# A change to a kernel

A Trainium2 kernel in raw Bass. Each change is traced through the code before it is run; then its result is given, and at the end why.

## The inputs

The reference program's inputs, by name, type and shape:

~~~text
x: float32 [8, 100, 256]
ctx_2048: float32 [8, 1444, 256]
mask_1xSxS2_ff0: float32 [1, 100, 1444]
g_xattn: float32 [2]
g_ffn: float32 [2]
L0_xattn_Wq: float32 [256, 2048]
L0_xattn_bq: float32 [2048]
L0_xattn_Wk: float32 [256, 512]
L0_xattn_bk: float32 [512]
L0_xattn_Wv: float32 [256, 512]
L0_xattn_bv: float32 [512]
L0_xattn_Wo: float32 [2048, 256]
L0_xattn_qn_w: float32 [128]
L0_xattn_kn_w: float32 [128]
L0_ffn_gate_weight: float32 [8, 256]
L0_ffn_wi: float32 [8, 256, 1024]
L0_ffn_wo: float32 [8, 1024, 256]
L1_xattn_Wq: float32 [256, 256]
L1_xattn_bq: float32 [256]
L1_xattn_Wkv: float32 [256, 512]
L1_xattn_bkv: float32 [512]
L1_xattn_Wp: float32 [256, 256]
L1_xattn_bp: float32 [256]
L1_ffn_Wr: float32 [8, 256]
L1_ffn_Wg: float32 [8, 176, 256]
L1_ffn_Wu: float32 [8, 176, 256]
L1_ffn_Wd: float32 [8, 256, 176]
L1_ffn_Wsg: float32 [352, 256]
L1_ffn_Wsu: float32 [352, 256]
L1_ffn_Wsd: float32 [256, 352]
~~~

## The kernel

This version passes the check below. Parts that the changes do not touch are left out, as marked.

~~~python
from contextlib import ExitStack
import itertools
import numpy as np
import concourse.bass as bass
from concourse import mybir
F32 = mybir.dt.float32
BF16 = mybir.dt.bfloat16
I16 = mybir.dt.int16
I32 = mybir.dt.int32
ALU = mybir.AluOpType
ACT = mybir.ActivationFunctionType
AX = mybir.AxisListType
P = 128
BANK = 512
B = 8
S = 100
T = B * S
NT = -(-T // P)
TR = T - (NT - 1) * P
SE = 1444
D = 256
DC = D // P
# ... lines 23 to 26 left out
class Space:
# ... lines 28 to 34 left out
    def sb(self, name, shape, dt=F32):
        return self.ctx.enter_context(self.nc.sbuf_tensor(f"{self.stage}_{name}", shape, dt))
    def ps(self, name, shape, dt=F32):
        return self.ctx.enter_context(self.nc.psum_tensor(f"{self.stage}_{name}", shape, dt))
    def sem(self, name):
        self.sems.append(self.nc.alloc_semaphore(f"{self.stage}_{name}"))
        return self.sems[-1]
class Chain:
    def __init__(self, eng, sem, base=0):
        self.eng, self.sem, self.base, self.n = eng, sem, base, 0
# ... lines 45 to 51 left out
def token_tiles(ap):
    full = ap[0:(NT - 1) * P, :].rearrange("(n p) d -> p n d", p=P)
    return full, ap[(NT - 1) * P:T, :]
def constants(nc, ident, ones):
    with ExitStack() as ctx:
        sp = Space(nc, ctx, "const")
# ... lines 58 to 60 left out
        def _(pool):
            pool.memset(ident[:, :], 0.0).then_inc(zeroed, 1)
            pool.wait_ge(zeroed, 1)
            pool.affine_select(out=ident[:, :], in_=ident[:, :], compare_op=ALU.not_equal, fill=1.0, base=0,
                               pattern=[[-1, P]], channel_multiplier=1).then_inc(made, 1)
            pool.memset(ones[:, :], 1.0).then_inc(made, 1)
def layer_norm(nc, stage, ident, x_src, add_src, gate, x_dst, xnT, xrow=None):
    with ExitStack() as ctx:
        sp = Space(nc, ctx, stage)
# ... lines 70 to 72 left out
        add = sp.sb("add", [P, NT, D]) if add_src is not None else None
# ... lines 74 to 76 left out
        loaded, cleared, tanhed, summed = (sp.sem(n) for n in ("loaded", "cleared", "tanhed", "summed"))
        dve_own, sqrted, normed, turned, evac, stored, var_ready = (
# ... lines 79 to 139 left out
        def _(pe):
# ... lines 141 to 143 left out
            for j in range(4):
                c, n0 = j // 2, 4 * (j % 2)
                tiles = range(n0, min(n0 + 4, NT))
                for n in tiles:
                    rows = P if n < NT - 1 else TR
                    at = (n - n0) * P
# ... lines 150 to 153 left out
KC = -(-SE // P)
KR = SE - (KC - 1) * P
SOFT = float(HD) ** -0.5
def attention0(nc, ident, ones, xnT, ctxT, maskT, Wq, bq, Wk, bkT, Wv, bvT, Wo, qn_w, kn_w, out):
    G = NH // NKV
    W = G * S
    NSLOT = B * NKV
    THIRD = KC // 3
# ... lines 162 to 165 left out
    ORDER = (1, 2, 0)
    rows_of = lambda c: P if c < KC - 1 else KR
    rows_in = lambda n: P if n < NT - 1 else TR
    with ExitStack() as ctx:
        sp = Space(nc, ctx, "a0")
# ... lines 171 to 195 left out
        acc = sp.sb("acc", [P, W])
# ... lines 197 to 206 left out
        bank = [psum[:, i, :] for i in range(8)]
        OB, MB = bank[6], bank[7]
# ... lines 209 to 261 left out
        def _(pe):
# ... lines 263 to 282 left out
            def project_keys(s, turns):
                b, g = divmod(s, NKV)
                for m in turns:
                    i = ORDER[m]
                    at, w = parts[i]
# ... lines 288 to 406 left out
        def _(dve):
# ... lines 408 to 411 left out
            def shift_queries(n):
                r = rows_in(n)
                for j in range(4):
# ... lines 415 to 417 left out
                    at = slice(j * BANK, (j + 1) * BANK)
# ... lines 419 to 480 left out
            def subtract(s):
# ... lines 482 to 485 left out
                for i in range(3):
                    at = slice(THIRD * i, THIRD * (i + 1))
# ... lines 488 to 526 left out
        def _(act):
            act.wait_ge(set_up, 2)
            def square_queries(n):
                r = rows_in(n)
                for j in range(4):
                    at = slice(j * BANK, (j + 1) * BANK)
# ... lines 533 to 550 left out
            def keys(s, m):
                g = s % NKV
                i = ORDER[m]
                at, w = parts[i]
# ... lines 555 to 560 left out
            def values(s, j):
# ... lines 562 to 564 left out
                if j < 2:
                    act.copy(V[:, s % 2, 4 * j:4 * j + 4, :].rearrange("p c d -> p (c d)"), bank[j][:, :]).then_inc(v_done, 1)
                else:
                    act.copy(V[:, s % 2, 8:11, :].rearrange("p c d -> p (c d)"), bank[2][:, 0:3 * HD])
                    act.copy(V[0:KR, s % 2, 11, :], bank[2][0:KR, 3 * HD:4 * HD]).then_inc(v_done, 1)
# ... lines 570 to 576 left out
            def exponential(s, i):
                at = slice(THIRD * i, THIRD * (i + 1))
                act.wait_ge(sub_done, 3 * s + i + 1)
                act.activation(pT[:, at, :], pT[:, at, :], ACT.Exp).then_inc(exp_done, 1)
            def copy_sum(s):
# ... lines 582 to 584 left out
                act.copy(total[:, :], bank[5][:, 0:W]).then_inc(sum_copied, 1)
# ... lines 586 to 607 left out
def route(own, pe_logits, exped, logits, gate, small, top, E, index_weight):
    dve = own.eng
    G, work, prob_ = gate[:, 0], gate[:, 1], gate[:, 2]
    masks = [gate[:, 3 + i] for i in range(top)]
# ... lines 612 to 617 left out
    dve.nop().then_inc(exped[0], 1)
# ... lines 619 to 631 left out
def moe0(nc, ident, ones, xnT, xrow, gateT, wi, wo, out):
    HC = I0 // P
    W4 = 4 * CAP
    NS = 4
    with ExitStack() as ctx:
        sp = Space(nc, ctx, "m0")
        gw = sp.sb("gw", [P, DC, E0])
        before = sp.sb("before", [P, P])
        slot_no = sp.sb("slot_no", [P, CAP])
        index_weight = sp.sb("index_weight", [P, NT, E0])
        gate = sp.sb("gate", [P, 4, NT, E0])
# ... lines 643 to 653 left out
        bank = [psum[:, i, :] for i in range(8)]
# ... lines 655 to 657 left out
        (set_up, loaded, logits_ready, to_exp, exp_done, own_, masked, ranked, spread, xd_ready, xd_evac,
         dt_ready, dt_evac, h_ready, gelu_done, e_ready, e_evac, ans_ready, ans_evac, stored,
         pool_own) = (sp.sem(n) for n in names)
        w_in = [sp.sem(f"w_in{j}") for j in range(NS)]
        block = ctx.enter_context(nc.Block())
        logits = bank[0][:, 0:NT * E0].rearrange("p (n e) -> p n e", n=NT)
        ranks = bank[1][:, 0:NT * E0].rearrange("p (n e) -> p n e", n=NT)
        @block.gpsimd
        def _(pool):
            pool.memset(before[:, :], 1.0).then_inc(pool_own, 1)
            pool.iota(slot_no[:, :], [[1, CAP]], 0, 0, allow_small_or_imprecise_dtypes=True).then_inc(set_up, 1)
            pool.iota(index_weight[:, :, :], [[0, NT], [-1, E0]], E0, 0,
                      allow_small_or_imprecise_dtypes=True).then_inc(set_up, 1)
            pool.memset(gate[:, 0], 0.0).then_inc(set_up, 1)
            pool.wait_ge(pool_own, 1)
            pool.affine_select(out=before[:, :], in_=before[:, :], compare_op=ALU.is_gt, fill=0.0, base=0,
                               pattern=[[1, P]], channel_multiplier=-1).then_inc(set_up, 1)
        @block.sync
        def _(sync):
            sync.dma_start(gw[:, :, :], gateT.rearrange("(c p) e -> p c e", p=P)).then_inc(loaded, 16)
            for i in range(0, E0 // NS):
                for j in range(NS):
                    sync.wait_ge(e_ready, NS * i + j + 1)
                    sync.dma_start(wi_t[:, j, :, :],
                                   wi[NS * i + j].rearrange("(c p) n -> p c n", p=P)).then_inc(w_in[j], 16)
                    sync.dma_start(wo_t[:, j, :, :],
                                   wo[NS * i + j].rearrange("(c p) n -> p c n", p=P)).then_inc(w_in[j], 16)
            full, rest = token_tiles(out)
            sync.wait_ge(ans_evac, NT)
            sync.dma_start(full, ans[:, 0:NT - 1, :]).then_inc(stored, 16)
            sync.dma_start(rest, ans[0:TR, NT - 1, :]).then_inc(stored, 16)
            sync.wait_ge(stored, 32)
        @block.vector
        def _(dve):
            own = Chain(dve, own_)
            dve.wait_ge(set_up, 4)
            prob_, masks = route(own, logits_ready, (to_exp, exp_done), logits, gate, small, 1, E0,
                                 index_weight[:, :, :])
            mask = masks[0]
            dve.nop().then_inc(masked, 1)
# ... lines 698 to 709 left out
            for n in range(NT):
                dve.tensor_tensor(disp[:, n, :, :], slot_is[:, n, :].unsqueeze(1).to_broadcast([P, E0, CAP]),
                                  kept[:, n, :].unsqueeze(2).to_broadcast([P, E0, CAP]),
                                  ALU.mult).then_inc(spread, 1)
            for j in range(4):
                k, half = j // 2, j % 2
# ... lines 716 to 718 left out
            for e in range(E0):
                for half in range(2):
                    w = min(4, NT - 4 * half)
                    cols = min(w * P, T - 4 * P * half)
                    dve.wait_ge(dt_ready, 2 * e + half + 1)
                    dve.tensor_copy(dispT[:, e, 4 * P * half:4 * P * half + cols],
                                    bank[6 + half][0:CAP, 0:cols]).then_inc(dt_evac, 1)
# ... lines 726 to 730 left out
            for n in range(NT):
                dve.wait_ge(ans_ready, n + 1)
                dve.tensor_scalar(ans[:, n, :], bank[n % 2][:, 0:D], small[:, 4, n:n + 1], None,
                                  ALU.mult).then_inc(ans_evac, 1)
        @block.scalar
        def _(act):
            act.wait_ge(to_exp, 1)
            act.activation(gate[:, 2], gate[:, 2], ACT.Exp).then_inc(exp_done, 1)
            for i in range(0, E0 // 2):
                for j in range(2):
                    if j == 0:
                        act.wait_ge(e_ready, NS + 2 * i)
                    for half in range(2):
                        act.wait_ge(h_ready, 4 * i + 2 * j + half + 1)
                        act.activation(hid[:, j, 4 * half:4 * half + 4, :].rearrange("p c s -> p (c s)"),
                                       bank[half + 2 * j][:, 0:W4], ACT.Gelu).then_inc(gelu_done, 1)
        @block.tensor
        def _(pe):
            pe.nop().then_inc(e_ready, NS)
            pe.wait_ge(loaded, 16)
            for n in range(NT):
                rows = P if n < NT - 1 else TR
                for k in range(DC):
                    mm = pe.matmul(logits[0:rows, n, :], xnT[:, k, n * P:n * P + rows], gw[:, k, :],
                                   start=(k == 0), stop=(k == DC - 1))
            mm.then_inc(logits_ready, 1)
            pe.wait_ge(masked, 1)
            pe.wait_ge(set_up, 4)
            for n in range(NT):
                for m in range(n + 1):
                    mm = pe.matmul(ranks[:, n, :], before[:, :] if m == n else ones[:, :], gate[:, 3, m, :],
# ... lines 762 to 764 left out
            for j in range(4):
                k, half = j // 2, j % 2
                for n in range(NT):
                    rows = P if n < NT - 1 else TR
                    mm = pe.matmul(bank[2 + j][:, 0:W4], xrow[0:rows, n, k * P:(k + 1) * P],
                                   disp[0:rows, n, 4 * half:4 * half + 4, :].rearrange("p e c -> p (e c)"),
                                   start=(n == 0), stop=(n == NT - 1))
                mm.then_inc(xd_ready, 1)
            for e in range(E0):
                for half in range(2):
                    if e:
                        pe.wait_ge(dt_evac, 2 * (e - 1) + half + 1)
                    for m in range(min(4, NT - 4 * half)):
                        n = 4 * half + m
                        rows = P if n < NT - 1 else TR
                        mm = pe.transpose(bank[6 + half][0:CAP, m * P:m * P + rows], disp[0:rows, n, e, :],
                                          ident[0:rows, 0:rows])
                    mm.then_inc(dt_ready, 1)
            pe.wait_ge(xd_evac, 4)
            def pair(ii, i, p):
                for j in range(2):
                    pe.wait_ge(w_in[2 * p + j], 32 * (ii + 1))
                    for half in range(2):
                        pe.wait_ge(gelu_done, 4 * i)
                        for c in range(4):
                            for k in range(DC):
                                mm = pe.matmul(bank[half + 2 * j][:, c * CAP:(c + 1) * CAP],
                                               wi_t[:, 2 * p + j, k, (4 * half + c) * P:(4 * half + c + 1) * P],
                                               xd[:, k, bass.ds(2 * i + j, 1), :].rearrange("p a c -> p (a c)"),
                                               start=(k == 0), stop=(k == DC - 1))
                        mm.then_inc(h_ready, 1)
                for j in range(2):
                    pe.wait_ge(gelu_done, 4 * i + 2 * j + 2)
                    pe.wait_ge(e_evac, 2 * i)
                    for c in range(HC):
                        mm = pe.matmul(bank[4 + j][0:CAP, 0:D], hid[:, j, c, :], wo_t[:, 2 * p + j, c, :],
                                       start=(c == 0), stop=(c == HC - 1))
                    mm.then_inc(e_ready, 1)
            for ii in range(0, E0 // NS):
                for p in range(NS // 2):
                    pair(ii, NS // 2 * ii + p, p)
            pe.wait_ge(e_evac, E0)
            for n in range(NT):
                rows = P if n < NT - 1 else TR
                if n >= 2:
                    pe.wait_ge(ans_evac, n - 1)
                for e in range(E0):
# ... lines 812 to 945 stand in the diff
NR = 4
RK = B * SE // NR
CH = 2 * -(-RK // (2 * P))
CR = (RK - (CH - 2) * P) // 2
NM = -(-RK // BANK)
LW = RK - (NM - 1) * BANK
LN255 = float(np.log(255.0))
QT1 = T // P
NMAIN = H1 * QT1
NLEFT = H1 // 4
NTILE = NMAIN + NLEFT
def kv1(nc, ident, ones, ctxT, Wkv, bkv, k_dram, v_dram, sv_dram):
    NPAIR = CH // 2
    assert NPAIR == 2 * NM
    rows_in = lambda u: P if u < NPAIR - 1 else CR
    def keys_of(u, c):
        at = 2 * u * P
        return slice(at + c * P, at + (c + 1) * P) if u < NPAIR - 1 else slice(at + c, RK, 2)
    C = H1 * HD1
    with ExitStack() as ctx:
        sp = Space(nc, ctx, "kv")
        w = sp.sb("w", [P, DC, 2 * C])
        bias = sp.sb("bias", [P, 2 * C])
        cx = sp.sb("ctx", [P, DC, RK])
        vrow = sp.sb("vrow", [P, NR * CH, C])
        vraw = sp.sb("vraw", [P, 2, 2, C])
# ... lines 972 to 987 left out
        names = ("w_in", "cx_used", "kv_ready", "k_evac", "v_evac", "v_added", "own", "khat_done", "hi_done", "split",
                 "turned", "t_evac", "vm_ready", "vt_ready", "vd_done", "vs_ready", "stored", "id_done", "v_done", "sv_done")
        (w_in, cx_used, kv_ready, k_evac, v_evac, v_added, own_, khat_done, hi_done, split, turned, t_evac, vm_ready, vt_ready,
         vd_done, vs_ready, stored, id_done, v_done, sv_done) = (sp.sem(n) for n in names)
        passed = sp.sem("passed")
        abs_done = sp.sem("abs_done")
        cx_in = [sp.sem(f"cx_in{m}") for m in range(NM)]
        stored_k = [sp.sem(f"stored_k{i}") for i in range(2)]
        stored_v = [sp.sem(f"stored_v{i}") for i in range(2)]
        block = ctx.enter_context(nc.Block())
        width = [BANK] * (NM - 1) + [LW]
        def values_of(j):
            at = slice(j * CH, (j + 1) * CH)
            return vrow[:, at, :], vint[:, j % 2].rearrange("p h c d -> p c h d")
        @block.sync
        def _(sync):
            sync.dma_start(w[:, :, :], Wkv.rearrange("(c p) n -> p c n", p=P)).then_inc(w_in, 16)
            sync.dma_start(bias[:, :], bkv.to_broadcast([P, 2 * C])).then_inc(w_in, 16)
            def load(r, m):
                sync.wait_ge(cx_used, NM * r + m + 1)
                at = m * BANK
                sync.dma_start(cx[:, :, at:at + width[m]],
                               ctxT[:, :, bass.ds(r * RK + at, width[m])].rearrange("c p n -> p c n")
# ... lines 1011 to 1026 left out
            sync.dma_start(sv_dram.rearrange("(c p) a -> p c a", p=P), vcol[:, :, 1:2],
                           allow_slow_non_contiguous=True).then_inc(stored, 16)
            for j in range(NR):
                sync.wait_ge(v_done, j + 1)
                at = slice(j * CH, (j + 1) * CH)
                sync.dma_start(v_dram[:, :, at, :].rearrange("h p c d -> p h (c d)"),
                               vint[:, j % 2].rearrange("p h c d -> p h (c d)")).then_inc(stored_v[j % 2], 16)
            sync.wait_ge(stored, 16)
# ... lines 1035 to 1039 left out
        def _(pool):
            pool.tensor_copy(id16[:, :], ident[:, :]).then_inc(id_done, 1)
# ... lines 1042 to 1044 left out
            pool.wait_ge(w_in, 32)
# ... lines 1046 to 1054 left out
            for r in range(0, NR):
                for u in range(NPAIR):
# ... lines 1057 to 1059 left out
                    pool.tensor_tensor(v, vraw[0:n, u % 2, 0:count, :],
                                       bias[0:n, C:2 * C].unsqueeze(1).to_broadcast([n, count, C]),
                                       ALU.add).then_inc(v_added, 1)
# ... lines 1063 to 1066 left out
        def _(pe):
            pe.nop().then_inc(cx_used, NM)
            pe.wait_ge(w_in, 32)
            pe.wait_ge(id_done, 2)
            for r in range(0, NR):
# ... lines 1072 to 1081 left out
                for u in range(NPAIR):
# ... lines 1083 to 1093 left out
                    if u % 2 == 1:
                        pe.nop().then_inc(cx_used, 1)
# ... lines 1096 to 1108 left out
        def _(act):
            def out_of_psum(r, u):
# ... lines 1111 to 1115 left out
                at = (u % 2) * 2 * P
                act.copy(kT[:, m % 2, :, at:at + count * n].rearrange("p q (n c) -> p c q n", c=count),
                         tps[:, u % 2, 0:count, :, 0:n]).then_inc(t_evac, 1)
            for r in range(0, NR):
                for u in range(NPAIR):
# ... lines 1121 to 1123 left out
                    act.copy(vraw[0:n, u % 2, 0:count, :], vps[0:n, u % 2, 0:count, :]).then_inc(v_evac, 1)
# ... lines 1125 to 1133 left out
        def _(dve):
            dve.wait_ge(w_in, 32)
# ... lines 1136 to 1140 left out
            def key_range(r, last=False):
                own = Chain(dve, own_, (OWN * NPAIR) * r)
                for u in range(NPAIR):
# ... lines 1144 to 1159 left out
                    dve.tensor_tensor(by_head(kh), by_head(k_),
                                      st[:, 1, 0:H].unsqueeze(2).to_broadcast([n, H, HD1]),
                                      ALU.mult).then_inc(khat_done, 1)
# ... lines 1163 to 1176 left out
            dve.nop().then_inc(sv_done, 1)
# ... lines 1178 to 1181 left out
            dve.nop().then_inc(vd_done, 1)
            dve.wait_ge(vs_ready, 1)
            own(dve.tensor_copy(vsc[:, :], xps[:, 1, 0:C]))
            for j in range(NR):
                v, to = values_of(j)
# ... lines 1187 to 1189 left out
                dve.tensor_scalar(to, v.rearrange("p c (h d) -> p c h d", h=H1), ROUND, ROUND, ALU.add,
                                  ALU.subtract).then_inc(v_done, 1)
def q1(nc, ident, xnT, Wq, bq, q_dram, nsq_dram, nsql_dram):
    C = H1 * HD1
    scale = float(HD1) ** -0.5
    with ExitStack() as ctx:
        sp = Space(nc, ctx, "q1")
# ... lines 1197 to 1207 left out
        (w_in, q_ready, own_, rep, turned, t_evac, stored, id_done, nsq) = (
            sp.sem(n) for n in names)
        stored_q = [sp.sem(f"stored_q{i}") for i in range(2)]
        block = ctx.enter_context(nc.Block())
        rows_of = lambda n: P if n < NT - 1 else TR
# ... lines 1213 to 1231 left out
        def _(pe):
            pe.wait_ge(w_in, 32)
            for n in range(NT):
                rows = rows_of(n)
# ... lines 1236 to 1241 left out
            for q4 in range(H1 // 4):
                if q4 >= 2:
                    pe.wait_ge(t_evac, q4 - 1)
                for n in range(NT):
                    rows = rows_of(n)
# ... lines 1247 to 1258 left out
        def _(dve):
# ... lines 1260 to 1262 left out
            for n in range(NT):
                rows = rows_of(n)
# ... lines 1265 to 1282 left out
def attention1(nc, ident, q_dram, nsq_dram, nsql_dram, k_dram, v_dram, sv_dram, Wp, bp, out):
    C = H1 * HD1
    NPAIR = 6
    NB = CH // 2
    UW = (3 * BANK, RK - 3 * BANK)
    UAT = (0, 3 * BANK)
# ... lines 1289 to 1305 left out
    with ExitStack() as ctx:
        sp = Space(nc, ctx, "a1")
# ... lines 1308 to 1329 left out
        res = sc[:, 1, 0:NT * D].rearrange("p (n d) -> p n d", n=NT)
        psum = sp.ps("banks", [P, 8, BANK])
        flat = psum[:, :, :].rearrange("p b n -> p (b n)")
        OB = (6, 7)
# ... lines 1334 to 1349 left out
        def _(sync):
# ... lines 1351 to 1386 left out
            sync.dma_start(svc[:, :], sv_dram.rearrange("(c p) a -> p (c a)", p=P),
                           allow_slow_non_contiguous=True).then_inc(w_in, 16)
            for g in range(NR):
                sync.dma_start(ql[rng(g)], q_dram[:, :, QT1 * P:T].rearrange("h p t -> p h t")).then_inc(w_in, 16)
            sync.dma_start(wp[:, :, :], Wp.rearrange("(c p) n -> p c n", p=P)).then_inc(w_in, 16)
            sync.dma_start(bpb[:, :], bp.to_broadcast([P, D])).then_inc(w_in, 16)
            sync.wait_ge(set_up, 1)
# ... lines 1394 to 1404 left out
            full, rest = token_tiles(out)
            sync.wait_ge(res_done, NT)
            sync.dma_start(full, res[:, 0:NT - 1, :]).then_inc(stored, 16)
            sync.dma_start(rest, res[0:TR, NT - 1, :]).then_inc(stored, 16)
            sync.wait_ge(stored, 32)
        @block.gpsimd
        def _(pool):
            pool.memset(qb[:, 1], 0.0).then_inc(q_cleared[1], 1)
            pool.memset(pi[:, :, RK:], 0).then_inc(set_up, 1)
            for t in range(NTILE):
                for g in range(NR):
# ... lines 1416 to 1418 left out
                    pool.tensor_scalar(pt[:, g], pp[:, g].bitcast(U8).rearrange("p b (q s) -> p b s q", s=2),
                                       1.0, 0.0, ALU.mult, ALU.add).then_inc(conv_done, 1)
        @block.scalar
        def _(act):
            for t in range(NTILE):
# ... lines 1424 to 1427 left out
                for g in range(NR):
                    if t:
                        wait_apart(act, pt_in[g], 16 * t, passed)
                    act.activation(pi[:, g, 0:RK], sc[:, (NR * t + g) % NPAIR, :], ACT.Exp,
                                   bias=nb[:, t % 2:t % 2 + 1], scale=1.0,
                                   accum_out=sums[:, j % 3, order[t][2], g:g + 1]).then_inc(exp_done, 1)
        @block.vector
        def _(dve):
            dve.memset(qb[:, 0], 0.0).then_inc(q_cleared[0], 1)
            dve.wait_ge(nsq_in, 16 * 5)
            dve.tensor_scalar(sq[:, :], nsq[:, :], -1.0, None, ALU.mult).then_inc(dve_ready, 1)
# ... lines 1439 to 1442 left out
            def bias(t):
                dve.wait_ge(max_found, t + 1)
                if t >= 2:
                    dve.wait_ge(exp_done, NR * (t - 1))
                dve.tensor_scalar(nb[:, t % 2:t % 2 + 1], top[:, t % 2:t % 2 + 1], -1.0, LN255,
                                  ALU.mult, ALU.add).then_inc(bias_done, 1)
            def sum_up(j):
                dve.tensor_reduce(osc[:, 0, 0:groups[j][3]], sums[:, j % 3, 0:groups[j][3], :], AX.X, ALU.add).then_inc(o_own, 1)
# ... lines 1451 to 1453 left out
            def outputs(j):
# ... lines 1455 to 1457 left out
                if kind == "main":
                    got = psum[:, OB[j % 2], 0:QT1 * HD1].rearrange("p (t d) -> p t d", t=QT1)
                    dve.tensor_tensor(ao[:, 0:QT1, h * HD1:(h + 1) * HD1], got,
                                      osc[:, 1, :].unsqueeze(2).to_broadcast([P, QT1, HD1]), ALU.mult).then_inc(o_evac, 1)
                else:
                    for i in range(4):
                        rows, at = slice(32 * i, 32 * i + 32), (4 * h + i) * HD1
                        dve.tensor_tensor(ao[0:TR, NT - 1, at:at + HD1], psum[rows, OB[j % 2], i * HD1:(i + 1) * HD1],
                                          osc[rows, 1, 0:1].to_broadcast([TR, HD1]), ALU.mult).then_inc(o_evac, 1)
            def evacuate(t):
                j = leaves.get(t)
                for u in range(NU):
# ... lines 1470 to 1474 left out
                    dve.tensor_tensor_reduce(sc[:, (NR * t + g) % NPAIR, UAT[s]:UAT[s] + w],
                                             flat[:, s * 3 * BANK:s * 3 * BANK + w],
                                             sq[:, column[t]:column[t] + 1].to_broadcast([P, w]), 1.0, -HUGE,
                                             ALU.mult, ALU.max, mx[:, t % 2, u:u + 1]).then_inc(a_done, 1)
# ... lines 1479 to 1492 left out
            dve.wait_ge(exp_done, NR * NTILE)
# ... lines 1494 to 1496 left out
            dve.wait_ge(w_in, 16 * N_WEIGHTS)
            for j in range(4):
# ... lines 1499 to 1501 left out
                dve.tensor_scalar(aoT[:, c, n0 * P:n0 * P + w], psum[:, j, 0:w], svc[:, c:c + 1], None,
                                  ALU.mult).then_inc(aot_evac, 1)
            for n in range(NT):
                rows = P if n < NT - 1 else TR
                dve.wait_ge(res_ready, n + 1)
                dve.tensor_tensor(res[0:rows, n, :], psum[0:rows, 4 + n % 3, 0:D], bpb[0:rows, :],
                                  ALU.add).then_inc(res_done, 1)
        @block.tensor
        def _(pe):
            def keys(u):
                g, s = u // 2, u % 2
                for n in range(3):
                    at = UAT[s] + n * BANK
# ... lines 1515 to 1535 left out
            def main_values(par, qt, bank):
                at = qt * HD1
# ... lines 1538 to 1540 left out
            def weigh(what, tile, u):
                values, to = what
# ... lines 1543 to 1545 left out
                for k in range(NB):
                    blk, c = NB // 2 * s + k // 2, k % 2
                    rows = P if blk < NB - 1 else CR
# ... lines 1549 to 1552 left out
            def value_piece(k):
# ... lines 1554 to 1558 left out
                if kind == "main":
                    weigh(main_values(h % 2, qt, OB[j % 2]), t, u)
                else:
                    if u == 0:
                        pe.wait_ge(vl_in, 16 * NR * (h + 1))
                    weigh(left_values(OB[j % 2]), t, u)
            for t in range(NTILE):
# ... lines 1566 to 1570 left out
                else:
                    pe.wait_ge(w_in, 16 * N_WEIGHTS)
# ... lines 1573 to 1580 left out
            for j in range(4):
                c, n0 = j // 2, 4 * (j % 2)
                for n in range(n0, min(n0 + 4, NT)):
                    rows = P if n < NT - 1 else TR
                    at = (n - n0) * P
                    mm = pe.transpose(psum[:, j, at:at + rows], ao[0:rows, n, c * P:(c + 1) * P], ident[0:rows, 0:rows])
                mm.then_inc(aot_ready, 1)
            pe.wait_ge(aot_evac, 4)
            for n in range(NT):
                rows = P if n < NT - 1 else TR
                if n >= 3:
                    pe.wait_ge(res_done, n - 2)
                for c in range(DC):
                    mm = pe.matmul(psum[0:rows, 4 + n % 3, 0:D], aoT[:, c, n * P:n * P + rows], wp[:, c, :],
                                   start=(c == 0), stop=(c == DC - 1))
                mm.then_inc(res_ready, 1)
def build_program(nc, a, out):
    def dram(name, shape, dt=F32):
        return nc.dram_tensor(name, shape, dt, kind="Internal").ap()
    xa, xb, xc = (dram(f"x_{n}", (T, D)) for n in "abc")
    add0, add1, add2, add3 = (dram(f"add_{n}", (T, D)) for n in range(4))
    q_dram = dram("q_int", (H1, 2 * HD1, T), F16)
    nsq_dram, nsql_dram = dram("q_scale", (P, NMAIN)), dram("q_scale_last", (TR, H1))
    k_dram = dram("k_split", (H1, P, RK), F16)
    v_dram = dram("v_int", (H1, P, NR * CH, HD1), BF16)
    sv_dram = dram("v_scale", (H1 * HD1, 1))
    with ExitStack() as ctx:
        sp = Space(nc, ctx, "all")
        ident, ones, xnT = sp.sb("ident", [P, P]), sp.sb("ones", [P, P]), sp.sb("xnT", [P, DC, T])
        constants(nc, ident, ones)
        layer_norm(nc, "ln0", ident, a["x"], None, None, None, xnT)
        attention0(nc, ident, ones, xnT, a["ctxT"], a["maskT"], a["Wq0"], a["bq0"], a["Wk0"], a["bk0T"], a["Wv0"],
                   a["bv0T"], a["Wo0"], a["qn_w"], a["kn_w"], add0.rearrange("(b s) d -> b s d", b=B))
        with nc.sbuf_tensor("all_xrow", [P, NT, D], F32) as xrow:
            layer_norm(nc, "ln1", ident, a["x"], add0, a["g_xattn"][0:1, 0:1], xa, xnT, xrow)
            moe0(nc, ident, ones, xnT, xrow, a["gateT0"], a["wi0"], a["wo0"], add1)
        layer_norm(nc, "ln2", ident, xa, add1, a["g_ffn"][0:1, 0:1], xb, xnT)
        kv1(nc, ident, ones, a["ctxT"], a["Wkv1"], a["bkv1"], k_dram, v_dram, sv_dram)
# ... lines 1619 to 1634 stand in the diff
        "maskT": i["mask_1xSxS2_ff0"].reshape(S, SE).T,
        "g_xattn": row(i["g_xattn"]), "g_ffn": row(i["g_ffn"]),
        "Wq0": i["L0_xattn_Wq"], "bq0": row(i["L0_xattn_bq"]), "Wk0": i["L0_xattn_Wk"], "bk0T": i["L0_xattn_bk"].reshape(NKV, HD).T,
        "Wv0": i["L0_xattn_Wv"], "bv0T": i["L0_xattn_bv"].reshape(NKV, HD).T, "Wo0": i["L0_xattn_Wo"],
        "qn_w": col(i["L0_xattn_qn_w"]), "kn_w": col(i["L0_xattn_kn_w"]),
        "gateT0": i["L0_ffn_gate_weight"].T, "wi0": i["L0_ffn_wi"], "wo0": i["L0_ffn_wo"],
        "Wq1": i["L1_xattn_Wq"], "bq1": row(i["L1_xattn_bq"]), "Wkv1": i["L1_xattn_Wkv"],
        "bkv1": row(i["L1_xattn_bkv"]), "Wp1": i["L1_xattn_Wp"], "bp1": row(i["L1_xattn_bp"]),
        "gateT1": i["L1_ffn_Wr"].T, "Wgu1": gate_up, "Wd1": down,
    }
def kernel(**inputs):
    import concourse.bacc as bacc
    from concourse.bass_utils import run_bass_kernel_spmd
    arrays = {n: np.ascontiguousarray(v) for n, v in lay_out({k: np.asarray(v) for k, v in inputs.items()}).items()}
    nc = bacc.Bacc("TRN2", target_bir_lowering=False, num_devices=1)
    args = {n: nc.dram_tensor(f"in_{n}", v.shape, mybir.dt.from_np(v.dtype), kind="ExternalInput").ap()
            for n, v in arrays.items()}
    out = nc.dram_tensor("out", (T, D), F32, kind="ExternalOutput").ap()
    build_program(nc, args, out)
    r = run_bass_kernel_spmd(nc, [{f"in_{n}": v for n, v in arrays.items()}], core_ids=[0])
    return r.results[0]["out"].reshape(B, S, D)
~~~

## The check

Each version is built for the chip and then run in the instruction-level simulator with its race detector on. The run must end, and the outputs must be finite and agree with the reference within bounds. A version can fail by a data race, a semaphore race, a deadlock, NaN or inf, wrong values, a read of memory that it has not written, or a refusal by the build. The simulator fills memory that was never written with NaN and refuses most reads of bytes that still belong to an earlier tile.

## Change 1, to the kernel above

~~~diff
--- before.py
+++ after.py
@@ -812,134 +812,158 @@
                     mm = pe.matmul(bank[n % 2][0:rows, 0:D], dispT[:, e, n * P:n * P + rows], eo[:, e, :],
                                    start=(e == 0), stop=(e == E0 - 1))
                 mm.then_inc(ans_ready, 1)
-E1, F1, FC1 = 8, 176, 88
-NX1 = E1 + 2
+E1, F1, FS1 = 8, 176, 352
+NROUT = E1 * F1 // P
+NCH1 = -(-(E1 * F1 + FS1) // P)
 TH = T // 2
-def moe1(nc, xnT, WrT, Wgu, Wd, out):
-    FN = F1 // FC1
+def moe1(nc, ident, xnT, WrT, Wgu, Wd, out):
+    ORDER = list(range(NROUT, NCH1)) + list(range(NROUT))
+    STEPS = [(c, half) for c in ORDER for half in range(2)]
+    NSH = 2 * (NCH1 - NROUT)
+    TURN_AT = NSH - 2
+    GROUPS = (0, 32, 64)
+    assert NROUT * P == E1 * F1
+    rows_of = lambda n: P if n < NT - 1 else TR
     with ExitStack() as ctx:
         sp = Space(nc, ctx, "m1")
         gw = sp.sb("gw", [P, DC, E1])
         index_weight = sp.sb("index_weight", [P, NT, E1])
         gate = sp.sb("gate", [P, 5, NT, E1])
-        weight = sp.sb("weight", [P, NT, NX1])
-        wcol = sp.sb("wcol", [P, 2, NT])
         small = sp.sb("small", [P, 6, NT])
-        wgu = sp.sb("wgu", [P, 2, DC, 2, F1])
-        wd = sp.sb("wd", [FC1, 2, FN, D])
-        silu = sp.sb("silu", [FC1, 2, TH])
-        gu = sp.sb("gu", [FC1, FN, T])
-        acc = sp.sb("acc", [P, NT, D])
+        wtok = sp.sb("wtok", [P, NT, E1])
+        part = sp.sb("part", [P, 3, NT, E1], BF16)
+        wrow = sp.sb("wrow", [P, NT, 96])
+        owner32 = sp.sb("owner32", [E1, E1 * F1])
+        owner = sp.sb("owner", [96, E1 * F1], BF16)
+        wT = sp.sb("wT", [96, T], BF16)
+        wgu = sp.sb("wgu", [P, NCH1, DC, 2, P])
+        wd = sp.sb("wd", [P, NCH1, D])
+        silu = sp.sb("silu", [P, 2, TH])
+        gu = sp.sb("gu", [P, NCH1, T])
+        res = sp.sb("res", [P, NT, D])
         psum = sp.ps("banks", [P, 8, BANK])
         bank = [psum[:, i, :] for i in range(8)]
-        names = ("set_up", "loaded", "logits_ready", "to_exp", "exp_done", "own", "w_in0", "w_in1", "g_ready", "u_ready",
-                 "silu_done", "gu_done", "o_ready", "o_done", "wcol_in", "stored", "weighted")
-        (set_up, loaded, logits_ready, to_exp, exp_done, own_, w_in0, w_in1, g_ready, u_ready, silu_done, gu_done,
-         o_ready, o_done, wcol_in, stored, weighted) = (sp.sem(n) for n in names)
-        w_in = (w_in0, w_in1)
-        logits = bank[0][:, 0:NT * E1].rearrange("p (n e) -> p n e", n=NT)
-        NQ = FN * 2
+        GB, UB, WB, OB = bank[0:2], bank[2:4], bank[4:6], bank[6:8]
+        names = ("set_up", "pool_own", "loaded", "logits_ready", "to_exp", "exp_done", "own", "w_split", "w_turned", "wT_done",
+                 "wgu_in", "wd_in", "g_ready", "u_ready", "w_ready", "silu_done", "gu_done", "gw_done", "o_ready", "o_done", "stored")
+        (set_up, pool_own, loaded, logits_ready, to_exp, exp_done, own_, w_split, w_turned, wT_done,
+         wgu_in, wd_in, g_ready, u_ready, w_ready, silu_done, gu_done, gw_done, o_ready, o_done, stored) = (sp.sem(n) for n in names)
+        logits = OB[0][:, 0:NT * E1].rearrange("p (n e) -> p n e", n=NT)
         block = ctx.enter_context(nc.Block())
         @block.gpsimd
         def _(pool):
             pool.iota(index_weight[:, :, :], [[0, NT], [-1, E1]], E1, 0,
                       allow_small_or_imprecise_dtypes=True).then_inc(set_up, 1)
             pool.memset(gate[:, 0], 0.0).then_inc(set_up, 1)
-            pool.memset(weight[:, :, E1:NX1], 1.0).then_inc(set_up, 1)
-            pool.memset(acc[:, :, :], 0.0).then_inc(set_up, 1)
+            pool.memset(wrow[:, :, :], 0.0).then_inc(set_up, 1)
+            pool.memset(owner32[:, :], 1.0).then_inc(pool_own, 1)
+            pool.memset(owner[:, :], 0.0).then_inc(pool_own, 1)
+            pool.wait_ge(pool_own, 2)
+            pool.affine_select(out=owner32[:, :], in_=owner32[:, :], compare_op=ALU.is_ge, fill=0.0, base=0,
+                               pattern=[[1, E1 * F1]], channel_multiplier=-F1).then_inc(pool_own, 1)
+            pool.wait_ge(pool_own, 3)
+            pool.affine_select(out=owner32[:, :], in_=owner32[:, :], compare_op=ALU.is_ge, fill=0.0, base=F1 - 1,
+                               pattern=[[-1, E1 * F1]], channel_multiplier=F1).then_inc(pool_own, 1)
+            pool.wait_ge(pool_own, 4)
+            for p in GROUPS:
+                pool.tensor_copy(owner[p:p + E1, :], owner32[:, :]).then_inc(set_up, 1)
         @block.sync
         def _(sync):
             sync.dma_start(gw[:, :, :], WrT.rearrange("(c p) e -> p c e", p=P)).then_inc(loaded, 16)
-            for i in range(0, NX1 // 2):
-                for j in range(2):
-                    sync.wait_ge(o_ready, 2 * NT * i + NT * j)
-                    sync.dma_start(wgu[:, j], Wgu[2 * i + j]).then_inc(w_in[j], 16)
-                    sync.dma_start(wd[:, j], Wd[2 * i + j]).then_inc(w_in[j], 16)
-            full, rest = token_tiles(out)
-            sync.wait_ge(o_done, NT * NX1)
-            sync.dma_start(full, acc[:, 0:NT - 1, :]).then_inc(stored, 16)
-            sync.dma_start(rest, acc[0:TR, NT - 1, :]).then_inc(stored, 16)
-            sync.wait_ge(stored, 32)
+            for c in ORDER:
+                sync.dma_start(wgu[:, c], Wgu[c]).then_inc(wgu_in, 16)
+            sync.dma_start(wd[:, :, :], Wd.rearrange("c p d -> p c d")).then_inc(wd_in, 16)
+            for n in range(NT):
+                sync.wait_ge(o_done, n + 1)
+                sync.dma_start(out[n * P:n * P + rows_of(n), :], res[0:rows_of(n), n, :]).then_inc(stored, 16)
+            sync.wait_ge(stored, 16 * NT)
         @block.scalar
         def _(act):
             act.wait_ge(to_exp, 1)
             act.activation(gate[:, 2], gate[:, 2], ACT.Exp).then_inc(exp_done, 1)
-            for i in range(0, NX1 // 2):
-                for j in range(2):
-                    for q in range(NQ):
-                        m = NQ * j + q
-                        act.wait_ge(g_ready, 2 * NQ * i + m + 1)
-                        if m >= 2:
-                            act.wait_ge(gu_done, 2 * NQ * i + m - 1)
-                        else:
-                            act.wait_ge(gu_done, 2 * NQ * i)
-                        act.activation(silu[:, q % 2, :], bank[q % 2][0:FC1, 0:TH], ACT.Silu).then_inc(silu_done, 1)
+            for i in range(len(STEPS)):
+                act.wait_ge(g_ready, i + 1)
+                if i >= 2:
+                    act.wait_ge(gu_done, i - 1)
+                act.activation(silu[:, i % 2, :], GB[i % 2][:, 0:TH], ACT.Silu).then_inc(silu_done, 1)
+                if i == TURN_AT:
+                    act.wait_ge(w_turned, 1)
+                    for half in range(2):
+                        at = half * 4 * P
+                        w = min(4 * P, T - at)
+                        act.copy(wT[:, at:at + w], OB[half][0:96, 0:w]).then_inc(wT_done, 1)
         @block.vector
         def _(dve):
             own = Chain(dve, own_)
-            dve.wait_ge(set_up, 4)
+            dve.wait_ge(set_up, 3)
             prob_, masks = route(own, logits_ready, (to_exp, exp_done), logits, gate, small, 2, E1,
                                  index_weight[:, :, :])
             own(dve.tensor_tensor(masks[0], masks[0], masks[1], ALU.add))
-            dve.tensor_tensor(weight[:, :, 0:E1], prob_, masks[0], ALU.mult).then_inc(weighted, 1)
-            dve.wait_ge(weighted, 1)
-            for i in range(0, NX1 // 2):
-                dve.wait_ge(o_done, 2 * NT * i)
-                dve.tensor_copy(wcol[:, :, :], weight[:, :, bass.ds(2 * i, 2)].rearrange("p n e -> p e n")
-                                ).then_inc(wcol_in, 1)
-                for j in range(2):
-                    for q in range(NQ):
-                        c, half = q // 2, q % 2
-                        m = NQ * j + q
-                        dve.wait_ge(silu_done, 2 * NQ * i + m + 1)
-                        dve.wait_ge(u_ready, 2 * NQ * i + m + 1)
-                        if q == 0:
-                            dve.wait_ge(o_ready, 2 * NT * i + NT * (j + 1))
-                        dve.tensor_tensor(gu[:, c, half * TH:(half + 1) * TH], silu[:, q % 2, :],
-                                          bank[2 + q % 2][0:FC1, 0:TH], ALU.mult).then_inc(gu_done, 1)
-                    if j == 0:
-                        dve.wait_ge(wcol_in, i + 1)
-                    for n in range(NT):
-                        rows = P if n < NT - 1 else TR
-                        dve.wait_ge(o_ready, 2 * NT * i + NT * (j + 1) + n + 1)
-                        if j:
-                            dve.wait_ge(o_done, 2 * NT * i + n + 1)
-                        dve.scalar_tensor_tensor(out=acc[0:rows, n, :], in0=bank[4 + n % 4][0:rows, 0:D],
-                                                 scalar=wcol[0:rows, j, n:n + 1], in1=acc[0:rows, n, :],
-                                                 op0=ALU.mult, op1=ALU.add).then_inc(o_done, 1)
+            own(dve.tensor_tensor(wtok[:, :, :], prob_, masks[0], ALU.mult))
+            for i, p in enumerate(GROUPS):
+                own(dve.tensor_copy(part[:, i], wtok[:, :, :]))
+                own(dve.tensor_copy(wrow[:, :, p:p + E1], part[:, i]))
+                if i < 2:
+                    own(dve.tensor_tensor(wtok[:, :, :], wtok[:, :, :], part[:, i], ALU.subtract))
+            dve.nop().then_inc(w_split, 1)
+            for i, (c, half) in enumerate(STEPS):
+                to = gu[:, c, half * TH:(half + 1) * TH]
+                dve.wait_ge(silu_done, i + 1)
+                dve.wait_ge(u_ready, i + 1)
+                dve.tensor_tensor(to, silu[:, i % 2, :], UB[i % 2][:, 0:TH], ALU.mult).then_inc(gu_done, 1)
+                if i >= NSH:
+                    dve.wait_ge(gu_done, i + 1)
+                    dve.wait_ge(w_ready, i - NSH + 1)
+                    dve.tensor_tensor(to, to, WB[i % 2][:, 0:TH], ALU.mult).then_inc(gw_done, 1)
+            for n in range(NT):
+                rows = rows_of(n)
+                dve.wait_ge(o_ready, n + 1)
+                dve.tensor_copy(res[0:rows, n, :], OB[n % 2][0:rows, 0:D]).then_inc(o_done, 1)
         @block.tensor
         def _(pe):
-            pe.nop().then_inc(o_ready, NT)
             pe.wait_ge(loaded, 16)
             for n in range(NT):
-                rows = P if n < NT - 1 else TR
+                rows = rows_of(n)
                 for k in range(DC):
                     mm = pe.matmul(logits[0:rows, n, :], xnT[:, k, n * P:n * P + rows], gw[:, k, :],
                                    start=(k == 0), stop=(k == DC - 1))
             mm.then_inc(logits_ready, 1)
-            pe.wait_ge(to_exp, 1)
-            for i in range(0, NX1 // 2):
-                for j in range(2):
-                    pe.wait_ge(w_in[j], 32 * (i + 1))
-                    for q in range(NQ):
-                        c, half = q // 2, q % 2
-                        m = NQ * j + q
-                        for which, ready in ((0, g_ready), (1, u_ready)):
-                            pe.wait_ge(gu_done, 2 * NQ * i + max(m - 1, 0))
-                            for k in range(DC):
-                                mm = pe.matmul(bank[2 * which + q % 2][0:FC1, 0:TH],
-                                               wgu[:, j, k, which, c * FC1:(c + 1) * FC1],
-                                               xnT[:, k, half * TH:(half + 1) * TH],
-                                               start=(k == 0), stop=(k == DC - 1))
-                            mm.then_inc(ready, 1)
-                    pe.wait_ge(gu_done, 2 * NQ * i + NQ * (j + 1))
+            for i, (c, half) in enumerate(STEPS):
+                if half == 0:
+                    pe.wait_ge(wgu_in, 16 * (i // 2 + 1))
+                for which, to, ready, used in ((0, GB, g_ready, silu_done), (1, UB, u_ready, gu_done)):
+                    if i >= 2:
+                        pe.wait_ge(used, i - 1)
+                    for k in range(DC):
+                        mm = pe.matmul(to[i % 2][:, 0:TH], wgu[:, c, k, which, :], xnT[:, k, half * TH:(half + 1) * TH],
+                                       start=(k == 0), stop=(k == DC - 1))
+                    mm.then_inc(ready, 1)
+                if i == TURN_AT:
+                    pe.wait_ge(w_split, 1)
                     for n in range(NT):
-                        rows = P if n < NT - 1 else TR
-                        pe.wait_ge(o_done, 2 * NT * i + max(NT * j + n - 3, 0))
-                        for c in range(FN):
-                            mm = pe.matmul(bank[4 + n % 4][0:rows, 0:D], gu[:, c, n * P:n * P + rows],
-                                           wd[:, j, c, :], start=(c == 0), stop=(c == FN - 1))
-                        mm.then_inc(o_ready, 1)
+                        rows = rows_of(n)
+                        mm = pe.transpose(OB[n // 4][0:96, (n % 4) * P:(n % 4) * P + rows], wrow[0:rows, n, :],
+                                          ident[0:rows, 0:rows])
+                    mm.then_inc(w_turned, 1)
+                if i >= NSH:
+                    if i == NSH:
+                        pe.wait_ge(wT_done, 2)
+                        pe.wait_ge(set_up, 6)
+                    if i >= NSH + 2:
+                        pe.wait_ge(gw_done, i - NSH - 1)
+                    pe.matmul(WB[i % 2][:, 0:TH], owner[:, c * P:(c + 1) * P], wT[:, half * TH:(half + 1) * TH],
+                              start=True, stop=True).then_inc(w_ready, 1)
+            pe.wait_ge(wd_in, 16)
+            pe.wait_ge(gu_done, len(STEPS))
+            pe.wait_ge(gw_done, len(STEPS) - NSH)
+            for n in range(NT):
+                rows = rows_of(n)
+                if n >= 2:
+                    pe.wait_ge(o_done, n - 1)
+                for c in range(NCH1):
+                    mm = pe.matmul(OB[n % 2][0:rows, 0:D], gu[:, c, n * P:n * P + rows], wd[:, c, :],
+                                   start=(c == 0), stop=(c == NCH1 - 1))
+                mm.then_inc(o_ready, 1)
 H1, HD1 = 16, 16
 F16 = mybir.dt.float16
 U8 = mybir.dt.uint8
@@ -1619,16 +1643,16 @@
         q1(nc, ident, xnT, a["Wq1"], a["bq1"], q_dram, nsq_dram, nsql_dram)
         attention1(nc, ident, q_dram, nsq_dram, nsql_dram, k_dram, v_dram, sv_dram, a["Wp1"], a["bp1"], add2)
         layer_norm(nc, "ln3", ident, xb, add2, a["g_xattn"][0:1, 1:2], xc, xnT)
-        moe1(nc, xnT, a["gateT1"], a["Wgu1"], a["Wd1"], add3)
+        moe1(nc, ident, xnT, a["gateT1"], a["Wgu1"], a["Wd1"], add3)
         layer_norm(nc, "end", ident, xc, add3, a["g_ffn"][0:1, 1:2], out, None)
 def lay_out(i):
     row = lambda v: v.reshape(1, -1)
     col = lambda v: v.reshape(-1, 1)
-    gate = np.concatenate([i["L1_ffn_Wg"], i["L1_ffn_Wsg"].reshape(2, F1, D)])
-    up = np.concatenate([i["L1_ffn_Wu"], i["L1_ffn_Wsu"].reshape(2, F1, D)])
-    gate_up = np.stack([gate, up], 1).reshape(NX1, 2, F1, DC, P).transpose(0, 4, 3, 1, 2)
-    down = np.concatenate([i["L1_ffn_Wd"], i["L1_ffn_Wsd"].reshape(D, 2, F1).transpose(1, 0, 2)])
-    down = down.reshape(NX1, D, F1 // FC1, FC1).transpose(0, 3, 2, 1)
+    pad = np.zeros((NCH1 * P - E1 * F1 - FS1, D), np.float32)
+    rows = lambda routed, shared: np.concatenate([routed.reshape(E1 * F1, D), shared, pad]).reshape(NCH1, P, D)
+    gate, up = rows(i["L1_ffn_Wg"], i["L1_ffn_Wsg"]), rows(i["L1_ffn_Wu"], i["L1_ffn_Wsu"])
+    gate_up = np.stack([gate, up]).reshape(2, NCH1, P, DC, P).transpose(1, 4, 3, 0, 2)
+    down = rows(i["L1_ffn_Wd"].transpose(0, 2, 1), i["L1_ffn_Wsd"].T)
     return {
         "x": i["x"].reshape(T, D),
         "ctxT": i["ctx_2048"].reshape(B * SE, DC, P).transpose(1, 2, 0),
~~~

### Trace

1. Hunks in order.
   - Constants: `NX1`, `FC1` go; `FS1`, `NROUT`, `NCH1` come.
   - `moe1` takes `ident`. `weight`, `wcol`, `acc` go; `wtok`, `part`, `wrow`, `owner32`, `owner`, `wT`, `res` come. `wgu` and `wd` hold every chunk at once.
   - PSUM: GB banks 0-1, UB 2-3, WB 4-5, OB 6-7; `logits` moves to bank 6.
   - Semaphores: `w_in0`, `w_in1`, `wcol_in` and `weighted` go; `wgu_in`, `wd_in`, `w_split`, `w_turned`, `wT_done`, `w_ready`, `gw_done`, `pool_own` come.
   - All five engine bodies are rewritten.
   - `build_program` passes `ident`; `lay_out` repacks weights into 128-row chunks.

2. Constants. `E1 * F1` = 1408 = 11*128, so `NROUT` = 11 and the assert holds. (1408+352)/128 rounds up to `NCH1` = 14, with 32 pad rows. `ORDER` is 11, 12, 13, 0..10; there are 28 steps, `NSH` = 6, `TURN_AT` = 4. `TH` = 400, `TR` = 32.

3. Space. `wgu` 28672 bytes, `gu` 44800, `wd` 14336, `res` 7168, `owner32` 5632, `owner` 2816, `silu` 3200, `wrow` 2688, `wT` 1600: near 114 KiB with the small tiles and the tensors held by "all". The limit is about 208 KiB, so space is no issue. PSUM is eight banks as before.

4. Layout. `np.stack([gate, up]).reshape(2, NCH1, P, DC, P).transpose(1, 4, 3, 0, 2)` gives (chunk, input row, DC, which, hidden), matching `wgu[:, c]` as [P, DC, 2, P]. `Wd` becomes (14, 128, 256), read as `"c p d -> p c d"`. The pad has zero gate and up, so silu(0)*0 = 0. Shapes agree.

5. Pool setup. `set_up` takes the iota, the gate memset and the `wrow` memset (3), then three copies into `owner` (6). DVE waits for 3, which are the first three increments of one FIFO engine. `owner32` is 1 where j - 176p >= 0 and 175 - j + 176p >= 0, which is the expert of hidden row j. Each pass waits on `pool_own`: 2, 3, 4. The copies write `owner[p:p + E1, :]` at starts 0, 32, 64, after its memset under the wait of 2. PE waits `set_up` 6 before reading `owner`. This closes on those waits.

6. Weight split on DVE. `wtok` is cut into three BF16 parts, each placed in `wrow` at columns 0, 32, 64. `dve.nop().then_inc(w_split, 1)` follows `own(...)`. A nop alone is no completion signal, so does `Chain` wait after its instruction? The body of `Chain` is left out. The printed `route(...)` followed by `dve.nop().then_inc(masked, 1)` shows only that the construction is used, not that it waits; this point stays undecided by the printed lines.

7. Transposes. At i = 4 PE waits `w_split` 1 and writes `OB[n // 4][0:96, ...]`: n = 0..3 in bank 6, n = 4..6 in bank 7 at columns 0, 128, 256, the last 32 wide. The ACT copies take 512 and 288 columns, exactly what was written. Bank 6 held the logits, whose DVE readers precede `w_split`. The BF16 destination `wT` is in SBUF, which is legal. All 96 rows are defined because `wrow` was zeroed.

8. Could the engines lock up? At steps 0 and 1 PE needs only weights. At i = 2 it needs `silu_done` 1 and `gu_done` 1; DVE reaches step 0 after the exp, which ACT does first on `to_exp`. At i = 4 PE needs `w_split`, signalled before DVE step 0. ACT at i = 4 needs `w_turned`, which PE signals after that step's matmuls. PE at i = 6 needs `wT_done` 2. No cycle.

9. Bank reuse. GB at step i needs `silu_done` i-1, so step i-2 has been read. UB needs `gu_done` i-1. WB at i = 8 needs `gw_done` 1, which is step 6, same bank 4; at i = 27 it needs 20, which is step 25, same bank 5. The in-place product waits `gu_done` i+1 and `w_ready` i-5. The tail waits `gu_done` 28 and `gw_done` 22, and OB at n = 2 needs `o_done` 1. OB's first tail write comes after `wT_done` 2, so ACT has finished reading. All ordered.

10. Weight loads. SP runs `for c in ORDER: sync.dma_start(wgu[:, c], Wgu[c]).then_inc(wgu_in, 16)` with nothing between the trips: fourteen DMAs in flight on one semaphore. PE runs `if half == 0: pe.wait_ge(wgu_in, 16 * (i // 2 + 1))`. At i = 0 it waits 16 and reads `wgu[:, 11]`; at i = 2 it waits 32 and reads `wgu[:, 12]`; at i = 26 it waits 224, the full total.

11. Is 16 proof that chunk 11 landed? Each DMA spreads over up to 16 engines, each adding 1 as its own share ends. The Trainium skill's page "DMA: Bandwidth & Descriptors" says that when two DMAs in flight share one semaphore, a wait for 16*(k+1) can pass before DMA k has fully landed, since DMA k+1's early completions fill the count; it asks for one semaphore per in-flight slot. Here, 15 increments from chunk 11 and one from chunk 12 satisfy the first wait. The same queue gives no order, as that page also states for DMAs through the same engine.

12. Does anything else order it? The deleted code used `w_in[j]` per slot, with `o_ready` holding the reload and a wait for 32, the full sum of the two DMAs then in flight on that slot. The new code has no hold on the SP side, and `wgu` chunks have no other signal. Waits 16 to 208 are thus partial counts over a shared semaphore; only 224 is complete. This suspicion follows through to a fault.

13. Other DMA semaphores: `wd_in` has one DMA and wait 16; `loaded` has one and 16; `stored` waits 16*7, its total. None of these is partial.

14. Weighing. Index arithmetic, banks, engine waits and space hold up. The one fault is `wgu_in`: thirteen of its fourteen waits can be met by different increments. It is also a possible early read of `wgu`, but the first thing a checker of waits would meet is the ambiguous wait at 16. The forecast is a semaphore race on `wgu_in`; the remaining doubt is whether the detector regards DMAs of one queue as completing in order.

Verdict before the run: it fails with a semaphore race (chance of passing: 9 in 100).

### Result

The version failed with a semaphore race.

~~~text
SemaphoreRace: PE (I-33857) waits for semaphore $110 m1_wgu_in >= 16, which can be met by SP (I-33495) (incremented it to 16) and also by SP (I-33503) (incremented it to 144): on hardware the wait may pass after either.
~~~

## Trying a fix

Steps 10 to 12 found this fault. SP's first load raises m1_wgu_in to 16 and its ninth to 144 (9 * 16), yet either can meet PE's first wait. Each chunk needs its own semaphore, which keeps all fourteen loads in flight.

~~~diff
--- before.py
+++ after.py
@@ -846,7 +846,8 @@
         GB, UB, WB, OB = bank[0:2], bank[2:4], bank[4:6], bank[6:8]
         names = ("set_up", "pool_own", "loaded", "logits_ready", "to_exp", "exp_done", "own", "w_split", "w_turned", "wT_done",
-                 "wgu_in", "wd_in", "g_ready", "u_ready", "w_ready", "silu_done", "gu_done", "gw_done", "o_ready", "o_done", "stored")
+                 "wd_in", "g_ready", "u_ready", "w_ready", "silu_done", "gu_done", "gw_done", "o_ready", "o_done", "stored")
         (set_up, pool_own, loaded, logits_ready, to_exp, exp_done, own_, w_split, w_turned, wT_done,
-         wgu_in, wd_in, g_ready, u_ready, w_ready, silu_done, gu_done, gw_done, o_ready, o_done, stored) = (sp.sem(n) for n in names)
+         wd_in, g_ready, u_ready, w_ready, silu_done, gu_done, gw_done, o_ready, o_done, stored) = (sp.sem(n) for n in names)
+        wgu_in = [sp.sem(f"wgu_in{c}") for c in range(NCH1)]
         logits = OB[0][:, 0:NT * E1].rearrange("p (n e) -> p n e", n=NT)
         block = ctx.enter_context(nc.Block())
@@ -872,5 +873,5 @@
             sync.dma_start(gw[:, :, :], WrT.rearrange("(c p) e -> p c e", p=P)).then_inc(loaded, 16)
             for c in ORDER:
-                sync.dma_start(wgu[:, c], Wgu[c]).then_inc(wgu_in, 16)
+                sync.dma_start(wgu[:, c], Wgu[c]).then_inc(wgu_in[c], 16)
             sync.dma_start(wd[:, :, :], Wd.rearrange("c p d -> p c d")).then_inc(wd_in, 16)
             for n in range(NT):
@@ -931,5 +932,5 @@
             for i, (c, half) in enumerate(STEPS):
                 if half == 0:
-                    pe.wait_ge(wgu_in, 16 * (i // 2 + 1))
+                    pe.wait_ge(wgu_in[c], 16)
                 for which, to, ready, used in ((0, GB, g_ready, silu_done), (1, UB, u_ready, gu_done)):
                     if i >= 2:
~~~

Each wgu_in[c] receives one DMA's 16 increments, so a wait for 16 names exactly the chunk that PE reads next, and half 1 follows it in program order. The stage goes from 21 semaphores to 34, close to the 32 that kv1 takes, so the count should fit. The remaining risk is a second fault behind the first, chiefly in the weight split or the left-out body of Chain. Chance of passing: 88 in 100.

The patched version passed the check.

The run confirms one semaphore per chunk, though not on a chip. The patch cures the fault: each wait for 16 is now the full count of the one load that PE reads next. It adds no wait on SP, so it gives up no overlap and only takes 13 more semaphores, which the build accepted. The forecast's worry about the left-out body of `Chain` did not show in this check. The printed lines show no other place to mend.

## Why change 1 failed

The deciding rule is on the Trainium skill's page "DMA: Bandwidth & Descriptors": a partial count on a semaphore shared by loads in flight does not name the load that ended. Before the change, `w_in[j]` carried two loads per slot, PE waited for both with `32 * (i + 1)`, and `o_ready` held back the reload.

A chip would be exposed as well: that page reports stale reads observed on trn2 from this pattern. For this kernel that is not run.

The trace in hindsight. Steps 10 and 11 decided it, and they hold. Step 3's figure is low: the tiles it lists, the small ones and the tensors of "all" come to about 118 KiB, not 114, still far below the limit. Step 6 rested on the left-out body of `Chain`; the patched version leaves those lines alone and passes, so the check accepts them there. The doubt in step 14, whether the detector treats loads of one queue as ending in order, is settled for the two loads that the message names: it does not.

To carry over. When a change replaces per-slot DMA semaphores by one semaphore counted across several loads in flight, check every wait that a load it does not count can help to meet: such a wait does not show that a particular load has landed. A wait below the final total is still sound where each uncounted load is ordered after the wait, or after the loads that the wait counted, as with `32 * (i + 1)` before the change.
